# A change to a kernel

A Trainium2 kernel in raw Bass. Each change is traced through the code before it is run; then its result is given, and at the end why.

## The inputs

From the reference program:

~~~python
kernel_name = 'mk_flamingo_gated_d4_seqx_r4_61c94e'
~~~

The reference program's inputs, by name, type and shape:

~~~text
x: float32 [2, 1024, 256]
ctx_1024: float32 [2, 154, 256]
mask_BxS2_bk0: bool [2, 154]
g_xattn: float32 [4]
g_ffn: float32 [4]
L0_xattn_w_q: float32 [256, 256]
L0_xattn_w_k: float32 [256, 256]
L0_xattn_w_v: float32 [256, 256]
L0_ffn_Wr: float32 [256, 8]
L0_ffn_W1: float32 [8, 256, 1024]
L0_ffn_b1: float32 [8, 1024]
L0_ffn_W2: float32 [8, 1024, 256]
L0_ffn_b2: float32 [8, 256]
L1_xattn_ln_x_g: float32 [256]
L1_xattn_ln_x_b: float32 [256]
L1_xattn_ln_l_g: float32 [256]
L1_xattn_ln_l_b: float32 [256]
L1_xattn_q_gamma: float32 [64]
L1_xattn_k_gamma: float32 [64]
L1_xattn_W_q: float32 [256, 256]
L1_xattn_W_kv: float32 [256, 512]
L1_xattn_W_out: float32 [256, 256]
L1_xattn_b_out: float32 [256]
L1_ffn_W1: float32 [8, 256, 512]
L1_ffn_b1: float32 [8, 512]
L1_ffn_W3: float32 [8, 256, 512]
L1_ffn_b3: float32 [8, 512]
L1_ffn_W2: float32 [8, 512, 256]
L1_ffn_b2: float32 [8, 256]
L1_ffn_Wg: float32 [256, 8]
L1_ffn_bg: float32 [8]
L1_ffn_Wf: float32 [256, 256]
L1_ffn_bf: float32 [256]
L2_xattn_w_sim: float32 [768]
L2_xattn_b_sim: float32 [1]
L2_xattn_W_qv: float32 [1024, 256]
L2_xattn_b_qv: float32 [256]
L2_ffn_gate_w: float32 [8, 256]
L2_ffn_gate_b: float32 [8]
L2_ffn_rms_w: float32 [8]
L2_ffn_w1: float32 [8, 256, 512]
L2_ffn_b1: float32 [8, 512]
L2_ffn_w2: float32 [8, 512, 256]
L2_ffn_b2: float32 [8, 256]
L3_xattn_ln_g: float32 [256]
L3_xattn_ln_b: float32 [256]
L3_xattn_Wq: float32 [256, 1024]
L3_xattn_Wkv: float32 [256, 2048]
L3_xattn_Wm: float32 [256, 1024]
L3_xattn_Wo: float32 [1024, 256]
L3_xattn_bo: float32 [256]
L3_ffn_wg: float32 [32, 256]
L3_ffn_w1: float32 [32, 256, 256]
L3_ffn_w2: float32 [32, 256, 256]
L3_ffn_w3: float32 [32, 256, 256]
L3_ffn_sw1: float32 [256, 256]
L3_ffn_sw2: float32 [256, 256]
L3_ffn_sw3: float32 [256, 256]
~~~

## The kernel

This version passes the check below. Parts that the changes do not touch are left out, as marked.

~~~python
from contextlib import ExitStack, contextmanager
import concourse.bass as bass
from concourse import mybir
F32 = mybir.dt.float32
F32R = mybir.dt.float32r
I32 = mybir.dt.int32
U32 = mybir.dt.uint32
ALU = mybir.AluOpType
ACT = mybir.ActivationFunctionType
AX = mybir.AxisListType
P = 128
BATCH, SEQ, D = 2, 1024, 256
TOKENS = BATCH * SEQ
TILES = TOKENS // P
BATCH_TILES = SEQ // P
DC = D // P
# ... lines 17 to 22 left out
    def __init__(self, engine, sem, first=0):
        self.engine, self.sem, self.first, self.n = engine, sem, first, 0
# ... lines 25 to 38 left out
def inverse_root(dve, step, out, value, scale, eps, scratch):
    v, half = scratch
# ... lines 41 to 47 left out
def row_statistics(dve, chip, sem, first, source, twice=False):
# ... lines 49 to 55 left out
def aggregate(dve, sem, first, stats, mean, inv_std, small, twice=False):
# ... lines 57 to 62 left out
    step = Steps(dve, sem, first + 3)
# ... lines 64 to 80 left out
def turn_act(act, chip, s, psum, scale=None, bias=None):
# ... lines 82 to 96 left out
    def sb(name, shape, dtype=F32):
        return stack.enter_context(nc.sbuf_tensor(f"{stage}_{name}", shape, dtype))
# ... lines 99 to 101 left out
    def sem(name):
        semaphores.append(nc.alloc_semaphore(name=f"{stage}_{name}"))
        return semaphores[-1]
# ... lines 105 to 113 left out
        sb, _, _ = scope(nc, stack, "chip", clear=False)
        self.x = sb("x", [P, TILES, D])
        self.xt = sb("xt", [P, DC, TOKENS])
# ... lines 117 to 125 left out
        self.before = sb("before", [P, P])
        self.ident = sb("ident", [P, P])
        self.ones = sb("ones", [P, P])
        self.gates = sb("gates", [P, 8])
# ... lines 130 to 133 left out
        sb, psum, sem = scope(nc, stack, "setup")
# ... lines 135 to 177 left out
def l0_attention(nc, chip, I):
    with ExitStack() as stack:
        sb, psum, sem = scope(nc, stack, "l0a")
# ... lines 181 to 184 left out
        xt = sb("xt", [P, 2, DC, P])
# ... lines 186 to 350 left out
    step = 1 if ascending else -1
# ... lines 352 to 362 left out
        yield engine.snap(g, min_val=1, max_val=max_tiles)
# ... lines 364 to 384 left out
def invert_slots(pe, out, at_lane, values, ready=None):
# ... lines 386 to 389 left out
        ins = pe.matmul(out, at_lane[:, n, :], values[:, n, :], start=n == 0, stop=n == entries - 1)
# ... lines 391 to 422 left out
def l0_ffn(nc, chip, I):
    E, F = 8, 1024
    FC = F // P
# ... lines 426 to 428 left out
    SLOT_TILES = MAX_TILES + 3
    rows = nc.dram_tensor("l0f_rows", [TOKENS + P, D], F32, kind="Internal").ap()
    sums = nc.dram_tensor("l0f_sums", [TOKENS + P, D], F32, kind="Internal").ap()
    with ExitStack() as stack:
        sb, psum, sem = scope(nc, stack, "l0f")
# ... lines 434 to 447 left out
        at_lane = sb("at_lane", [P, TILES, P], F32R)
        spare, table = sb("spare", [P, SLOT_TILES]), sb("table", [P, SLOT_TILES], I32)
        in_index, out_index = sb("in_index", [P, 1], I32), sb("out_index", [P, 1], I32)
# ... lines 451 to 454 left out
        p_xt = psum("p_xt", [P, 512])
        p_hidden = psum("p_hidden", [P, HB, 512])
        p_y = psum("p_y", [P, 512])
# ... lines 458 to 463 left out
        all_stored, indexed, out_indexed, first_loaded, x_ready, taken, summed = sem("all_stored"), sem("indexed"), sem("out_indexed"), sem("first_loaded"), sem("x_ready"), sem("taken"), sem("summed")
# ... lines 465 to 592 left out
        def _(dve):
# ... lines 594 to 632 left out
            with dve.Fori(0, E) as e:
                with tiles_of_expert(dve, tile_counts, e, g, MAX_TILES) as at:
# ... lines 635 to 637 left out
                    dve.tensor_tensor(y_tile[:], p_y[:, 0:D], tile_of(b2, e), ALU.add).then_inc(y_kept, 1)
# ... lines 639 to 643 left out
def l1_ffn(nc, chip, I):
    E, F, K = 8, 512, 2
    FC = F // P
    MAX_TILES = K * TILES + E - 1
    SLOT_TILES = MAX_TILES + 3
    ENTRIES = K * TILES
    rows = nc.dram_tensor("l1f_rows", [TOKENS + P, D], F32, kind="Internal").ap()
    outs = nc.dram_tensor("l1f_outs", [K * TOKENS + P, D], F32, kind="Internal").ap()
    with ExitStack() as stack:
        sb, psum, sem = scope(nc, stack, "l1f")
# ... lines 654 to 670 left out
        at_lane = sb("at_lane", [P, ENTRIES, P], F32R)
        signed, distance, padding, second = (sb(n, [P, SLOT_TILES]) for n in ("signed", "distance", "padding", "second"))
        in_table, out_table = sb("in_table", [P, SLOT_TILES], I32), sb("out_table", [P, SLOT_TILES], I32)
        in_index, out_index = sb("in_index", [P, 1], I32), sb("out_index", [P, 1], I32)
# ... lines 675 to 680 left out
        p_xt = psum("p_xt", [P, 512])
        p_h = psum("p_h", [P, 4, 512])
        p_y = psum("p_y", [P, 512])
# ... lines 684 to 693 left out
        indexed, out_indexed, first_loaded, x_ready, taken, summed, out_placed = sem("indexed"), sem("out_indexed"), sem("first_loaded"), sem("x_ready"), sem("taken"), sem("summed"), sem("out_placed")
# ... lines 695 to 725 left out
        def _(pool):
# ... lines 727 to 735 left out
            pool.indirect_dma_start(x_tile[:], None, rows, bass.IndirectOffsetOnAxis(in_table[:, 0:1], 0)).then_inc(first_loaded, 16)
            pool.indirect_dma_start(x_land[:], None, rows, bass.IndirectOffsetOnAxis(in_table[:, 1:2], 0)).then_inc(x_loaded, 16)
            pool.wait_ge(placed, 1)
            later = pool.value_load(later_tiles[0:1, 0:1], min_val=1, max_val=MAX_TILES)
            def move_tile(at, first):
                pool.wait_ge(x_loaded, at * 16)
                pool.sem_inc(taken, 1)
                pool.tensor_copy(in_index[:], column(in_table, at + 1)).then_inc(indexed, 1)
                pool.wait_ge(x_turned, at)
                pool.sem_inc(taken, 1)
                pool.tensor_copy(x_tile[:], x_land[:]).then_inc(x_ready, 1)
                pool.wait_ge(indexed, at)
                pool.wait_ge(x_ready, at)
                pool.sem_inc(taken, 1)
                pool.indirect_dma_start(x_land[:], None, rows, bass.IndirectOffsetOnAxis(in_index[:], 0)).then_inc(x_loaded, 16)
# ... lines 751 to 754 left out
                pool.wait_ge(y_kept, at + 1)
                pool.wait_ge(out_indexed, at)
                pool.sem_inc(taken, 1)
                pool.indirect_dma_start(outs, bass.IndirectOffsetOnAxis(out_index[:], 0), y_tile[:], None).then_inc(y_stored, 16)
# ... lines 759 to 766 left out
            pool.wait_ge(x_loaded, done * 16)
# ... lines 768 to 770 left out
        def _(pe):
# ... lines 772 to 774 left out
            pe.transpose(p_y[:, 0:2 * E * FC], b13_rows[:], chip.ident[0:2 * E * FC, 0:2 * E * FC]).then_inc(b_turned, 1)
# ... lines 776 to 778 left out
            invert_slots(pe, p_route[:, 384:384 + SLOT_TILES], at_lane[:], of_token[:], lanes_shown).then_inc(inverted, 1)
            pe.sem_inc(h_done, 4)
            pe.sem_inc(y_done, 1)
            def turn_rows(landed, count):
# ... lines 783 to 785 left out
                ins.then_inc(x_turned, 1)
# ... lines 787 to 789 left out
            with pe.Fori(0, E // 2) as i:
                for u in range(2):
                    pe.wait_ge(w_loaded[u], i * 48 + 48)
                    pe.sem_inc(passed, 1)
                    with tiles_of_expert(pe, tile_counts, i * 2 + u, g, MAX_TILES) as at:
# ... lines 795 to 805 left out
                        pe.wait_ge(y_kept, at)
# ... lines 807 to 829 left out
        def _(act):
# ... lines 831 to 855 left out
            for t in range(TILES):
# ... lines 857 to 859 left out
                act.copy(mixed_t[:, t % 4, :], p_h[:, t % 2, 0:D]).then_inc(mixed_kept, 1)
        @block.vector
        def _(dve):
# ... lines 863 to 884 left out
            dve.tensor_copy(b13[:], p_y[:, 0:2 * E * FC]).then_inc(b_kept, 1)
# ... lines 886 to 905 left out
            dve.sem_inc(y_kept, 1)
# ... lines 907 to 909 left out
            def keep_turned(turnings):
                dve.wait_ge(x_turned, turnings)
                dve.tensor_copy(xt_tile[:], p_xt[:, 0:D]).then_inc(x_kept, 1)
# ... lines 913 to 917 left out
            with dve.Fori(0, E) as e:
                with tiles_of_expert(dve, tile_counts, e, g, MAX_TILES) as at:
                    dve.wait_ge(h_kept, at * 3)
                    for half in range(2):
                        dve.wait_ge(h_done, at * 4 + (2 * half + 1))
# ... lines 923 to 925 left out
                        dve.wait_ge(h_done, at * 4 + (2 * half + 2))
# ... lines 927 to 933 left out
                    dve.tensor_tensor(y_tile[:], p_y[:, 0:D], tile_of(b2, e), ALU.add).then_inc(y_kept, 1)
# ... lines 935 to 952 left out
def l2_attention(nc, chip, I):
    with ExitStack() as stack:
        sb, psum, sem = scope(nc, stack, "l2a")
# ... lines 956 to 989 left out
        def _(pe):
            pe.wait_ge(loaded, 48)
            pe.transpose(pa[:, 0, 0:6], wsim_rows[:], chip.ident[0:6, 0:6]).then_inc(wsim_turned, 1)
# ... lines 993 to 1092 left out
        def _(act):
            def keep(i):
                act.wait_ge(turned, i + 1)
                act.copy(columns_of(chip.xt, i), in_bank(pa[:, i % 2, :])).then_inc(xt_kept, 1)
# ... lines 1097 to 1107 left out
            for i in range(STEPS):
# ... lines 1109 to 1119 left out
                act.copy(columns_of(hq_t, i), in_bank(pd[:])).then_inc(hq_kept, 1)
# ... lines 1121 to 1134 left out
        def _(dve):
# ... lines 1136 to 1174 left out
            dve.tensor_scalar(b_qv[:], b_qv[:], chip.gates[:, 2:3], None, ALU.mult).then_inc(gb_made, 1)
# ... lines 1176 to 1209 left out
def l2_ffn(nc, chip, I):
    E, F = 8, 512
    FC = F // P
    BLOCK = 512
    BLOCKS = TOKENS // BLOCK
    with ExitStack() as stack:
        sb, psum, sem = scope(nc, stack, "l2f")
# ... lines 1217 to 1227 left out
        p_h, p_y, p_s = psum("p_h", [P, FC, 512]), psum("p_y", [P, 2, 512]), psum("p_s", [P, 2, 512])
        turn = TurnSemaphores(sem, "t")
        (loaded, gate_turned, gate_kept, norm_steps, routed, squared, exped, route_steps, h_done, h_kept, pair_kept, y_done, y_kept, added) = (
            sem(n) for n in ("loaded", "gate_turned", "gate_kept", "norm_steps", "routed", "squared", "exped", "route_steps",
                             "h_done", "h_kept", "pair_kept", "y_done", "y_kept", "added"))
        w_hi_made, w_lo_made, x_hi_made, x_lo_made, lo_made, passed = (sem(n) for n in ("w_hi_made", "w_lo_made", "x_hi_made", "x_lo_made", "lo_made", "passed"))
# ... lines 1234 to 1258 left out
        def _(pool):
            with pool.Fori(0, E // 2) as i:
                for u in range(2):
                    pool.wait_ge(w_loaded[u], i * 32 + 32)
                    pool.wait_ge(y_done, i * (4 * BLOCKS) + (2 * (u + 1) * BLOCKS + 1))
                    pool.sem_inc(passed, 1)
                    pool.tensor_copy(w_hi[:, u, :, :], w[:, u, :, :]).then_inc(w_hi_made, 1)
        @block.tensor
        def _(pe):
# ... lines 1268 to 1281 left out
            def run(i, more):
# ... lines 1283 to 1299 left out
                def multiply_out(n):
# ... lines 1301 to 1303 left out
                    for bank in range(2):
                        pe.wait_ge(y_kept, at * 2 + (bank + 1))
# ... lines 1306 to 1320 left out
        def _(act):
            turn_act(act, chip, turn, p_h)
            act.wait_ge(gate_kept, 3)
            for b in range(BLOCKS):
                tokens = slice(b * BLOCK, (b + 1) * BLOCK)
                act.wait_ge(turn.turned_read, 4 * (b + 1))
                act.copy(x_hi[:, :, tokens], chip.xt[:, :, tokens]).then_inc(x_hi_made, 1)
            act.sem_inc(h_kept, FC)
            with act.Fori(0, E // 2) as i:
                act.wait_ge(h_kept, i * (2 * BLOCKS * FC) + FC)
                act.copy(b1_pair[:], b1[:, bass.ds(i * (2 * FC), 2 * FC)]).then_inc(pair_kept, 1)
# ... lines 1332 to 1344 left out
        def _(dve):
# ... lines 1346 to 1374 left out
            dve.sem_inc(y_kept, 2)
            dve.sem_inc(lo_made, FC)
            def add_up(i, n):
                b = n % BLOCKS
                for bank in range(2):
                    dve.wait_ge(y_done, i * (4 * BLOCKS) + (2 * n + bank + 2 + 4 * BLOCKS))
                    part = y[:, b * 4 + 2 * bank:b * 4 + 2 * bank + 2, :].rearrange("p t d -> p (t d)")
                    dve.tensor_tensor(part, p_y[:, bank, :], part, ALU.add).then_inc(y_kept, 1)
# ... lines 1383 to 1424 left out
    row, rows = CHUNKS[c - BATCH_TILES]
# ... lines 1426 to 1447 left out
class Attention:
    def __init__(self, sb, psum, sem, projected, gate, split=False, out_t=None):
# ... lines 1450 to 1482 left out
        self.spread_done, self.ot_done, self.passed = sem("spread_done"), sem("ot_done"), sem("passed")
# ... lines 1484 to 1509 left out
def attention_prepare(pool, chip, a):
# ... lines 1511 to 1521 left out
    pool.tensor_scalar(a.minus[:], chip.ident[0:8, 0:8], -1.0, None, ALU.mult).then_inc(a.prepared, 1)
# ... lines 1523 to 1533 left out
        ins = pe.transpose(bank[0:8, 0:P], a.maxima[:, h * 8:h * 8 + 8], chip.ident[:])
# ... lines 1535 to 1541 left out
        ins = pe.matmul(bank[:, 0:D], a.out_t[:, 1 - u, t * P:(t + 1) * P], project.w_out(unit), start=True, stop=True)
# ... lines 1543 to 1547 left out
        ins = pe.matmul(bank[:, 0:D], a.out_t[:, u, t * P:(t + 1) * P], project.w_out(unit + 1), start=True, stop=True)
    else:
        ins = project.pe(pe, bank, name, unit, u)
# ... lines 1551 to 1563 left out
        at, end = c * BLOCK, min((c + 1) * BLOCK, KEYS)
        masked = mask is not None and c == 2
        ins = pe.matmul(banks[:, c, 0:end - at], lhs, a.k1[:, u, h, at:end], start=True, stop=not masked)
# ... lines 1567 to 1572 left out
    at = {}
# ... lines 1574 to 1577 left out
        at[name] = 14 + 2 * j
    at["nA"], at["nB"] = 24, 38
    for j, name in enumerate(LAST_OUT):
        at[name] = 28 + 2 * j
    for j, name in enumerate(OWN_FIRST):
        at[name] = 36 + j
    return at
def attention_pe(pe, chip, a, unit, u, uses, project, mask=None, following=True):
    slots = side_slots(bool(a.parts))
    pe.wait_ge(a.k_doubled, unit * 96 + 96)
    before = uses.read
# ... lines 1589 to 1594 left out
        row, rows = key_chunk(c)
# ... lines 1596 to 1609 left out
        row, rows = key_chunk(c)
# ... lines 1611 to 1624 left out
    for at in range(0, SLOTS_OF_UNIT, a.slots_together):
# ... lines 1626 to 1642 left out
        row, rows = key_chunk(c)
# ... lines 1644 to 1662 left out
def keep_group(act, a, unit, g):
    act.wait_ge(a.pv_done, unit * SLOTS_OF_UNIT + (10 * (g + 1) + a.pt_slots))
    act.wait_ge(a.ot_done, number(unit, g) + 1)
    act.copy(a.out[0:HEAD + 1, g % 2, :], a.o_bank[0:HEAD + 1, :]).then_inc(a.o_kept, 1)
def keep_part_act(act, a, uses, name, unit, u):
# ... lines 1668 to 1680 left out
    for h in range(2):
        hi, _ = head_rows(h)
        act.copy(to[hi, u, h, columns], bank[hi, 0:columns.stop - columns.start]).then_inc(a.hi_kept, 1)
# ... lines 1684 to 1709 left out
        ins = dve.tensor_tensor(out, bank[hi, 0:columns.stop - columns.start], source[hi, u, h, columns].bitcast(F32), ALU.subtract)
# ... lines 1711 to 1720 left out
def attention_dve(dve, chip, a, unit, u, uses, project, following=True):
# ... lines 1722 to 1755 left out
def scale_group(pool, a, k, g, parity):
    pool.wait_ge(a.ot_done, k + 2)
    pool.wait_ge(a.returned, k * 16 + 16)
    pool.sem_inc(a.passed, 1)
    pool.partition_broadcast(a.shared[0:HEAD, :], a.inverse[:], channels=HEAD).then_inc(a.spread_done, 1)
    pool.wait_ge(a.spread_done, k + 2)
    pool.sem_inc(a.passed, 1)
# ... lines 1763 to 1769 left out
def attention_sync(sp, a, unit, u, following=True, extra=None):
# ... lines 1771 to 1784 left out
        ins = act.copy(a.out[HEAD:HEAD + 1, 1, n * P:(n + 1) * P], chip.ones[HEAD:HEAD + 1, :])
# ... lines 1786 to 1804 left out
def first_maxima_pe(pe, chip, a, project, mask=None):
# ... lines 1806 to 1835 left out
def l1_attention(nc, chip, I):
    PAIRS = 2
    INNER = 2 * HEAD * PAIRS
    HEADS = 2 * PAIRS
    CT = 2 * BATCH
    SCALE = HEAD ** -0.5
    OFF = 1e30
    with ExitStack() as kept_stack:
        sb, _, sem = scope(nc, kept_stack, "l1a")
# ... lines 1845 to 1852 left out
        with ExitStack() as stack:
# ... lines 1854 to 1861 left out
            sums, inv, half, value = (sb(n, [P, TILES + CT, 2 * HEADS]) for n in ("sums", "inv", "half", "value"))
# ... lines 1863 to 1899 left out
            def _(pe):
                pe.wait_ge(loaded, LOADED)
                pe.transpose(pt[:, 0, 0:10], rows_in[:], chip.ident[0:10, 0:10]).then_inc(rows_turned, 1)
# ... lines 1903 to 1956 left out
            def _(act):
                act.wait_ge(rows_turned, 1)
                act.copy(columns[:], pt[:, 0, 0:10]).then_inc(rows_kept, 1)
# ... lines 1960 to 1962 left out
                for b in range(BATCH):
                    for c, (row, rows) in enumerate(CHUNKS):
                        act.copy(mask_columns[0:rows, 2 * b + c:2 * b + c + 1], pc[0:rows, 0, 2 * b + c:2 * b + c + 1]).then_inc(mask_kept, 1)
# ... lines 1966 to 1973 left out
                def keep_tile(n):
# ... lines 1975 to 1977 left out
                    act.copy(qk[0:rows, t, first:2 * INNER], pq[0:rows, bank, first:2 * INNER]).then_inc(qk_kept, 1)
# ... lines 1979 to 1981 left out
                    act.copy(v_all[0:rows, t, :], pv[0:rows, bank, 0:INNER]).then_inc(v_kept, 1)
# ... lines 1983 to 2002 left out
            def _(dve):
# ... lines 2004 to 2006 left out
                dve.tensor_scalar(gb[:], gb[:], chip.gates[:, 1:2], None, ALU.mult).then_inc(gb_made, 1)
# ... lines 2008 to 2049 left out
        with ExitStack() as stack:
            sb, psum, sem = scope(nc, stack, "l1a2")
            a = Attention(sb, psum, sem, projected=False, gate=chip.gates[:, 1:2],
# ... lines 2053 to 2061 left out
            def keep_hi_act(act, unit, u, n):
                if 2 <= n < 7:
                    name = Q_PARTS[n - 2]
                    to = a.q1 if name[0] == "q" else a.k1
                    for h in range(2):
                        hi, _ = head_rows(h)
                        act.copy(to[hi, u, h, part_columns(name)], source_of(name, unit // 2, u)[hi]).then_inc(a.hi_kept, 1)
# ... lines 2069 to 2133 left out
def l3_attention(nc, chip, I):
    PAIRS = 8
    INNER = 2 * HEAD * PAIRS
    SCALE = HEAD ** -0.5
    with ExitStack() as stack:
        sb, psum, sem = scope(nc, stack, "l3a")
# ... lines 2140 to 2143 left out
        a = Attention(sb, psum, sem, projected=True, gate=chip.gates[:, 3:4], split=True)
# ... lines 2145 to 2148 left out
        def load_weights(sp, pair):
            for k, (name, at) in enumerate((("L3_xattn_Wq", 0), ("L3_xattn_Wkv", 0), ("L3_xattn_Wkv", INNER), ("L3_xattn_Wm", 0))):
                sp.dma_start(w[:, k, :, :], I[name].rearrange("(c p) n -> p c n", p=P)[:, :, bass.ds(pair * P + at, P)]).then_inc(w_loaded, 16)
        def load_w_out(sp, pair):
            sp.dma_start(wo[:], I["L3_xattn_Wo"][bass.ds(pair * P, P), :]).then_inc(wo_loaded, 16)
# ... lines 2154 to 2211 left out
        def _(pe):
            pe.sem_inc(a.pv_done, a.pt_slots)
            pe.wait_ge(loaded, 48)
            pe.transpose(a.side[:, 0, 0:2 * DC], ln_rows[:], chip.ident[0:2 * DC, 0:2 * DC]).then_inc(ln_turned, 1)
# ... lines 2216 to 2225 left out
        def _(act):
            attention_start_act(act, chip, a)
            act.wait_ge(ln_turned, 1)
            act.copy(ln[:], a.side[:, 0, 0:2 * DC]).then_inc(ln_kept, 1)
# ... lines 2230 to 2236 left out
        def _(dve):
# ... lines 2238 to 2249 left out
            for name in OWN_LAST:
                add_output(dve, chip, a, a.epilogue(BATCH * PAIRS - 1), name, 1)
        @block.gpsimd
        def _(pool):
# ... lines 2254 to 2259 left out
            attention_units(pool, PAIRS, lambda unit, u, following: attention_pool(pool, a, unit, u))
            attention_end(None, None, pool, a, BATCH * PAIRS - 1)
def l3_ffn(nc, chip, I, out):
    E, F, K = 32, 256, 4
    G, KEPT_GROUPS = 8, 4
# ... lines 2265 to 2271 stand in the diff
    FAR = 65536.0
    TAKEN, NEVER = -4.0, -9.0
    TOKEN_AT, WEIGHTS_AT, ROW = D, D + 4, D + 4 + E
    rows = nc.dram_tensor("l3f_rows", [TOKENS + PIECE_COLUMNS * P, ROW], F32, kind="Internal").ap()
    sums = nc.dram_tensor("l3f_sums", [TOKENS + PIECE_COLUMNS * P, D], F32, kind="Internal").ap()
    with ExitStack() as stack:
        sb, psum, sem = scope(nc, stack, "l3f")
        wg_rows, wg = sb("wg_rows", [E, D]), sb("wg", [P, DC, E])
        sw1, sw3, sw2 = sb("sw1", [P, DC, F]), sb("sw3", [P, DC, F]), sb("sw2", [P, FC, D])
        w1, w3, w2 = sb("w1", [P, 2, DC, F]), sb("w3", [P, 2, DC, F]), sb("w2", [P, 2, FC, D])
        empty = sb("empty", [P, PIECE_COLUMNS, ROW])
        x_ext = sb("x_ext", [P, TILES, ROW])
# ... lines 2284 to 2290 left out
        best, total = sb("best", [P, TILES]), sb("total", [P, TILES])
        slot, lane, column_of = (sb(n, [P, TILES, K], I32) for n in ("slot", "lane", "column_of"))
        lanes, columns, ids, own = sb("lanes", [P, P], I32), sb("columns", [P, TABLE], I32), sb("ids", [P, TILES]), sb("own", [P, TABLE])
# ... lines 2294 to 2304 stand in the diff
         route_steps, rows_kept, columns_shown, tokens_shown, lanes_shown, inverted, tabled, indexed, z_done,
         z_silu_kept, z_kept, z_out, z_added, x_turned, xt_kept, h_done, silu_kept, h_kept, y_done, y_kept, y_free,
         summed, based, copied, meta_kept, weighed, probs_kept, taken) = (sem(n) for n in (
            "loaded", "s_loaded", "zeroed", "constants", "norm_steps", "wg_turned", "wg_kept", "routed", "exped",
            "chose", "ranked", "route_steps", "rows_kept", "columns_shown", "tokens_shown", "lanes_shown", "inverted",
            "tabled", "indexed", "z_done", "z_silu_kept", "z_kept", "z_out", "z_added", "x_turned", "xt_kept",
            "h_done", "silu_kept", "h_kept", "y_done", "y_kept", "y_free", "summed", "based", "copied", "meta_kept",
# ... lines 2312 to 2317 stand in the diff
                sp.dma_start(w[:, u, :, :], expert(I[name], e).rearrange("(c p) f -> p c f", p=P)).then_inc(w_loaded[u], 16)
        def experts(engine, run):
            with engine.Fori(0, E // 2 - 1) as i:
# ... lines 2321 to 2325 left out
        def _(sp):
            sp.dma_start(wg_rows[:], I["L3_ffn_wg"]).then_inc(loaded, 16)
            for w, name in ((sw1, "L3_ffn_sw1"), (sw3, "L3_ffn_sw3"), (sw2, "L3_ffn_sw2")):
# ... lines 2329 to 2334 left out
            sp.wait_ge(turn.staged, TILES)
            sp.wait_ge(weighed, 3)
            sp.wait_ge(constants, 8)
# ... lines 2338 to 2344 stand in the diff
                    sp.wait_ge(y_done, e * 3 + 4)
                    load_expert(sp, e + 2, u)
            experts(sp, run)
# ... lines 2348 to 2352 left out
        def _(pool):
# ... lines 2354 to 2357 left out
            pool.iota(empty[:, :, TOKEN_AT], [[P, PIECE_COLUMNS]], base=TOKENS, channel_multiplier=1, **iota).then_inc(zeroed, 1)
            pool.iota(restart[:], [[0, E], [1, TILES]], base=0, channel_multiplier=0, **iota).then_inc(constants, 1)
            pool.iota(bases[:], [[PIECE_COLUMNS * P, E], [0, TILES]], base=1, channel_multiplier=0, **iota).then_inc(constants, 1)
            table_constants(pool, constants, lanes[:], columns[:], ids[:])
            pool.iota(own[:], [[0, E], [P, PIECE_COLUMNS]], base=0, channel_multiplier=1, **iota).then_inc(constants, 1)
            pool.memset(x_ext[:, :, TOKEN_AT:WEIGHTS_AT], 0.0).then_inc(constants, 1)
            pool.wait_ge(constants, 7)
            pool.iota(x_ext[:, :, TOKEN_AT], [[P, TILES]], base=0, channel_multiplier=1, **iota).then_inc(constants, 1)
            pool.memset(groups[:, :, G:G + K], NEVER).then_inc(constants, 1)
            pool.memset(open_scores[:, :, E:E + K], NEVER).then_inc(constants, 1)
            pool.wait_ge(weighed, 1)
            pool.tensor_tensor(probs[:], probs[:], chosen[:], ALU.mult).then_inc(weighed, 1)
# ... lines 2370 to 2382 stand in the diff
                    pool.wait_ge(indexed, e + 1)
                    pool.sem_inc(taken, 1)
                    fetch(u)
# ... lines 2386 to 2388 left out
                pool.wait_ge(meta_kept, e + 1)
                pool.wait_ge(y_kept, e * 3 + 4)
                pool.sem_inc(taken, 1)
                for j, (at, n) in enumerate(PIECES):
                    pool.indirect_dma_start(sums, bass.IndirectOffsetOnAxis(token_index[0:n, u, j:j + 1], 0), y_rows[0:n, u, j, :], None,
# ... lines 2394 to 2402 left out
        def _(pe):
# ... lines 2404 to 2415 left out
            for t in range(TILES):
                pe.wait_ge(turn.turned_read, t + 1)
                for c in range(DC):
                    ins = pe.matmul(p_y[:, 1, t * E:(t + 1) * E], chip.xt[:, c, t * P:(t + 1) * P], wg[:, c, :],
                                    start=c == 0, stop=c == DC - 1)
            ins.then_inc(routed, 1)
            def shared_hidden(b):
                if b >= 1:
                    pe.wait_ge(z_kept, b * FC)
                for f in range(FC):
                    for k, w in ((0, sw1), (2, sw3)):
                        for c in range(DC):
                            ins = pe.matmul(p_h[:, k + f, :], w[:, c, f * P:(f + 1) * P], chip.xt[:, c, b * 512:(b + 1) * 512],
                                            start=c == 0, stop=c == DC - 1)
# ... lines 2430 to 2442 stand in the diff
            shared_out(0)
            pe.wait_ge(chose, 1)
            rhs = chosen[:].rearrange("p t e -> p e t")
            pe.matmul(p_y[:, 0, :].rearrange("p (e t) -> p e t", e=E), chip.before[:], rhs, start=True, stop=True)
            pe.matmul(p_y[:, 1, :].rearrange("p (e t) -> p e t", e=E), chip.ones[:], rhs, start=True, stop=True).then_inc(ranked, 1)
# ... lines 2448 to 2450 left out
            for n in range(ENTRIES):
                if n % TABLE_CHUNK == 0:
                    pe.wait_ge(lanes_shown, n // TABLE_CHUNK + 1)
                if n % COLUMN_CHUNK == 0:
                    pe.wait_ge(tokens_shown, (n + COLUMN_CHUNK) // K)
                ins = pe.matmul(p_y[:, 0, 0:TABLE], at_lane[:, n, :], of_token[:, n, :], start=n == 0, stop=n == ENTRIES - 1)
            ins.then_inc(inverted, 1)
            shared_out(2)
# ... lines 2459 to 2469 stand in the diff
                pe.wait_ge(xt_kept, e * DC + (DC + 1))
                pe.wait_ge(h_kept, e * FC + 1)
                for f in range(FC):
                    for k, w in ((0, w1), (2, w3)):
                        for c in range(DC):
                            ins = pe.matmul(p_h[:, k + f, 0:CAP], w[:, u, c, f * P:(f + 1) * P], xt[:, u, c, :],
                                            start=c == 0, stop=c == DC - 1)
                    ins.then_inc(h_done, 1)
                if more or u == 0:
                    turn_rows(e + 1, 1 - u, i + u)
                pe.wait_ge(y_kept, e * 3 + 1)
                for f, j in ((0, 0), (0, 2), (1, 0), (1, 2), (0, 1), (1, 1)):
                    at, n = PIECES[j]
                    pe.wait_ge(h_kept, e * FC + (f + 2))
                    ins = pe.matmul(p_y[0:n, j // 2, j % 2 * D:j % 2 * D + D], hidden[:, f, at:at + n], w2[:, u, f, :],
# ... lines 2485 to 2491 stand in the diff
        @block.scalar
        def _(act):
# ... lines 2494 to 2497 left out
            act.copy(probs[:], scores[:]).then_inc(probs_kept, 1)
# ... lines 2499 to 2506 left out
            for t in range(TILES):
                if t % (COLUMN_CHUNK // K) == 0:
                    act.wait_ge(columns_shown, t // (COLUMN_CHUNK // K) + 1)
# ... lines 2510 to 2513 left out
            def run(e, u, i, more):
                for f in range(FC):
# ... lines 2516 to 2521 stand in the diff
            row_statistics(dve, chip, norm_steps, 0, chip.x)
            dve.wait_ge(wg_turned, 1)
            dve.tensor_copy(wg[:], p_y[:, 0, 0:DC * E].rearrange("p (c e) -> p c e", c=DC)).then_inc(wg_kept, 1)
# ... lines 2525 to 2529 left out
            p_logits = p_y[:, 1, :].rearrange("p (t e) -> p t e", e=E)
# ... lines 2531 to 2546 left out
                step(ins)
            def shared_mult(b):
# ... lines 2549 to 2561 stand in the diff
            step(dve.tensor_tensor(open_scores[:, :, 0:E].rearrange("p t (g n) -> p t g n", g=G), scores[:].rearrange("p t (g n) -> p t g n", g=G),
# ... lines 2563 to 2569 stand in the diff
            step(dve.tensor_scalar(total[:], total[:], 1e-9, None, ALU.add))
# ... lines 2571 to 2576 stand in the diff
            step(dve.tensor_scalar(upto[:], rank[:], float(CAP), FAR, ALU.is_ge, ALU.mult))
            step(dve.tensor_tensor(rank[:], rank[:], upto[:], ALU.add))
            step(dve.tensor_tensor(rank[:], rank[:], bases[:], ALU.add))
# ... lines 2580 to 2588 left out
            for n in range(0, ENTRIES, COLUMN_CHUNK):
                dve.tensor_tensor(of_token[:, n:n + COLUMN_CHUNK, :], spread(flat_column[:, n:n + COLUMN_CHUNK], TABLE),
                                  columns[:].unsqueeze(1).to_broadcast([P, COLUMN_CHUNK, TABLE]), ALU.is_equal).then_inc(columns_shown, 1)
# ... lines 2592 to 2604 stand in the diff
            shared_add(3)
            def keep_xt(e, u):
                dve.wait_ge(x_turned, e + 1)
                for c in range(DC):
                    dve.tensor_copy(xt[:, u, c, :], p_xt[:, c, 0:CAP]).then_inc(xt_kept, 1)
# ... lines 2610 to 2622 stand in the diff
                    dve.wait_ge(y_done, e * 3 + 1)
                    dve.tensor_tensor(hidden[:, f, :], silu[:, f, :], p_h[:, 2 + f, 0:CAP], ALU.mult).then_inc(h_kept, 1)
                if more or u == 0:
                    keep_xt(e + 1, 1 - u)
                dve.wait_ge(y_free, e + 1)
# ... lines 2628 to 2634 stand in the diff
                                      ).then_inc(y_kept, 1)
                if more or u == 0:
                    keep_meta(e + 1, 1 - u, e + 2)
            step(dve.memset(table[:, TABLE:], TOKENS))
            for counted in (xt_kept, h_kept, y_kept):
# ... lines 2640 to 2645 left out
        chip = Chip(nc, stack)
# ... lines 2647 to 2660 left out
    arrays, I = {}, {}
# ... lines 2662 to 2664 left out
        I[name] = nc.dram_tensor(f"in_{name}", a.shape, mybir.dt.from_np(a.dtype), kind="ExternalInput").ap()
# ... lines 2666 to 2669 left out
~~~

## The check

Each version is built for the chip and then run in the instruction-level simulator with its race detector on. The run must end, and the outputs must be finite and agree with the reference within bounds. A version can fail by a data race, a semaphore race, a deadlock, NaN or inf, wrong values, a read of memory that it has not written, or a refusal by the build. The simulator fills memory that was never written with NaN and refuses most reads of bytes that still belong to an earlier tile.

## Change 1, to the kernel above

~~~diff
--- before.py
+++ after.py
@@ -2265,7 +2265,9 @@
     FC = F // P
     CAP = TOKENS * K * 5 // (E * 4)
     PIECES = ((0, P), (P, P), (2 * P, CAP - 2 * P))
-    PIECE_COLUMNS = len(PIECES)
+    PIECE_COLUMNS, WHOLE = len(PIECES), 2
+    REST = PIECES[WHOLE][1]
+    PAIRS, AT_ONCE = E // 2, 4
     TABLE = E * PIECE_COLUMNS
     ENTRIES = TILES * K
     COLUMN_CHUNK = 16
@@ -2294,11 +2296,14 @@
         of_token = sb("of_token", [P, ENTRIES, TABLE], F32R)
         at_lane = sb("at_lane", [P, ENTRIES, P], F32R)
         spare, table = sb("spare", [P, TABLE]), sb("table", [P, TABLE + 2 * PIECE_COLUMNS], I32)
-        in_index = sb("in_index", [P, 2, PIECE_COLUMNS], I32)
-        token_index, row_weight = sb("token_index", [P, 2, 3], I32), sb("row_weight", [P, 2, 3])
+        in_index, rest_index = sb("in_index", [P, 2, WHOLE], I32), sb("rest_index", [P, PAIRS], I32)
+        rest_weight, rest_tile = sb("rest_weight", [REST, 2, PAIRS]), sb("rest_tile", [P, D])
+        token_index, row_weight = sb("token_index", [P, 2, PIECE_COLUMNS], I32), sb("row_weight", [P, 2, WHOLE])
         z_silu, z_hidden = (chip.xn[:, n:n + 4, :].rearrange("p (f a) d -> p f (a d)", f=FC) for n in (0, 4))
-        x_rows, xt = sb("x_rows", [P, 2, 3, ROW]), sb("xt", [P, 2, DC, CAP])
+        x_rows, xt = sb("x_rows", [P, 2, WHOLE, ROW]), sb("xt", [P, 2, DC, CAP])
         silu, hidden, y_rows = sb("silu", [P, FC, CAP]), sb("hidden", [P, FC, CAP]), sb("y_rows", [P, 2, 3, D])
+        rest_flat = at_lane[:].bitcast(F32).rearrange("p n l -> p (n l)")[:, 0:PAIRS * ROW]
+        rest_rows = rest_flat.rearrange("p (i r) -> p i r", r=ROW)
         p_xt, p_h, p_y = psum("p_xt", [P, DC, 512]), psum("p_h", [P, 4, 512]), psum("p_y", [P, 2, 512])
         turn = TurnSemaphores(sem, "t")
         (loaded, s_loaded, zeroed, constants, norm_steps, wg_turned, wg_kept, routed, exped, chose, ranked,
@@ -2312,6 +2317,8 @@
             "weighed", "probs_kept", "taken"))
         w_loaded = [sem("w_loaded0"), sem("w_loaded1")]
         x_loaded = [sem("x_loaded0"), sem("x_loaded1")]
+        rest_loaded = [sem(f"rest_loaded{q}") for q in range(PAIRS // AT_ONCE)]
+        rest_indexed, rest_weighed, rest_ready, rest_kept, passed = sem("rest_indexed"), sem("rest_weighed"), sem("rest_ready"), sem("rest_kept"), sem("passed")
         block = stack.enter_context(nc.Block())
         def load_expert(sp, e, u):
             for w, name, inner in ((w1, "L3_ffn_w1", DC), (w3, "L3_ffn_w3", DC), (w2, "L3_ffn_w2", FC)):
@@ -2338,7 +2345,7 @@
             for q in range(4):
                 sp.dma_start(rows[4 * q * P:4 * (q + 1) * P, :].rearrange("(t p) d -> p t d", p=P), x_ext[:, 4 * q:4 * (q + 1), :]
                              ).then_inc(rows_kept, 16)
-            sp.wait_ge(z_added, TILES)
+            sp.wait_ge(z_added, TILES // 2)
             sp.dma_start(sums[0:TOKENS, :].rearrange("(t p) d -> p t d", p=P), chip.x[:]).then_inc(based, 16)
             def run(e, u, i, more):
                 if more:
@@ -2370,13 +2377,34 @@
             pool.wait_ge(weighed, 2)
             pool.tensor_tensor(x_ext[:, :, WEIGHTS_AT:ROW], probs[:], spread(total[:], E), ALU.mult).then_inc(weighed, 1)
             def fetch(u):
-                for j, (at, n) in enumerate(PIECES):
-                    pool.indirect_dma_start(x_rows[0:n, u, j, :], None, rows, bass.IndirectOffsetOnAxis(in_index[0:n, u, j:j + 1], 0)
+                for j in range(WHOLE):
+                    pool.indirect_dma_start(x_rows[:, u, j, :], None, rows, bass.IndirectOffsetOnAxis(in_index[:, u, j:j + 1], 0)
                                             ).then_inc(x_loaded[u], 16)
+            def fetch_rests(q):
+                for i in range(q * AT_ONCE, (q + 1) * AT_ONCE):
+                    pool.indirect_dma_start(rest_rows[:, i, :], None, rows, bass.IndirectOffsetOnAxis(rest_index[:, i:i + 1], 0)
+                                            ).then_inc(rest_loaded[q], 16)
+            def weigh_rests(q):
+                pool.wait_ge(rest_loaded[q], 16 * AT_ONCE)
+                for i in range(q * AT_ONCE, (q + 1) * AT_ONCE):
+                    for u in range(2):
+                        at = WEIGHTS_AT + 2 * i + u
+                        pool.tensor_copy(rest_weight[:, u, i:i + 1], rest_rows[u * REST:(u + 1) * REST, i, at:at + 1]).then_inc(rest_weighed, 1)
+                pool.wait_ge(rest_weighed, 2 * AT_ONCE * (q + 1))
+                pool.sem_inc(rest_ready, AT_ONCE)
             pool.wait_ge(rows_kept, 80)
             pool.wait_ge(tabled, 1)
+            last_of = table[:, 0:TABLE].rearrange("p (i u j) -> p i u j", u=2, j=PIECE_COLUMNS)
+            for u in range(2):
+                pool.tensor_copy(rest_index[u * REST:(u + 1) * REST, :], last_of[0:REST, :, u, WHOLE]).then_inc(rest_indexed, 1)
             for u in range(2):
                 fetch(u)
+            pool.wait_ge(rest_indexed, 2)
+            fetch_rests(0)
+            for q in range(PAIRS // AT_ONCE):
+                if q + 1 < PAIRS // AT_ONCE:
+                    fetch_rests(q + 1)
+                weigh_rests(q)
             pool.wait_ge(based, 32)
             def run(e, u, more, first=False):
                 if more:
@@ -2430,13 +2458,13 @@
                     ins.then_inc(z_done, 1)
             def shared_out(b):
                 pe.wait_ge(z_kept, (b + 1) * FC)
-                for t in range(4):
-                    at = 4 * b + t
-                    if at >= 2:
-                        pe.wait_ge(z_added, at - 1)
-                    for f in range(FC):
-                        ins = pe.matmul(p_xt[:, t % 2, 0:D], z_hidden[:, f, t * P:(t + 1) * P], sw2[:, f, :],
-                                        start=f == 0, stop=f == FC - 1)
+                for half in range(2):
+                    if b >= 1:
+                        pe.wait_ge(z_added, 2 * b - 1 + half)
+                    for t in (2 * half, 2 * half + 1):
+                        for f in range(FC):
+                            ins = pe.matmul(p_xt[:, half, t % 2 * D:(t % 2 + 1) * D], z_hidden[:, f, t * P:(t + 1) * P], sw2[:, f, :],
+                                            start=f == 0, stop=f == FC - 1)
                     ins.then_inc(z_out, 1)
             pe.wait_ge(s_loaded, 48)
             shared_hidden(0)
@@ -2459,11 +2487,16 @@
             shared_hidden(3)
             shared_out(3)
             def turn_rows(e, u, i):
-                pe.wait_ge(x_loaded[u], i * 48 + 48)
+                pe.wait_ge(x_loaded[u], i * (16 * WHOLE) + 16 * WHOLE)
+                pe.wait_ge(rest_kept, i + 1)
+                pe.sem_inc(passed, 1)
                 pe.wait_ge(xt_kept, e * DC + 1)
+                rest = slice(u * REST, (u + 1) * REST)
                 for c in range(DC):
-                    for j, (at, n) in enumerate(PIECES):
-                        ins = pe.transpose(p_xt[:, c, at:at + n], x_rows[0:n, u, j, c * P:(c + 1) * P], chip.ident[0:n, 0:n])
+                    for j, (at, n) in enumerate(PIECES[0:WHOLE]):
+                        pe.transpose(p_xt[:, c, at:at + n], x_rows[:, u, j, c * P:(c + 1) * P], chip.ident[:])
+                    at, n = PIECES[WHOLE]
+                    ins = pe.transpose(p_xt[:, c, at:at + n], rest_tile[rest, c * P:(c + 1) * P], chip.ident[rest, rest])
                 ins.then_inc(x_turned, 1)
             def run(e, u, i, more):
                 pe.wait_ge(w_loaded[u], i * 48 + 48)
@@ -2485,7 +2518,7 @@
                                     start=f == 0, stop=f == FC - 1)
                     if f == FC - 1:
                         ins.then_inc(y_done, 1)
-            pe.wait_ge(z_added, TILES)
+            pe.wait_ge(z_added, TILES // 2)
             pe.sem_inc(y_done, 1)
             turn_rows(0, 0, 0)
             experts(pe, run)
@@ -2516,6 +2549,13 @@
                     act.wait_ge(h_done, e * FC + (f + 1))
                     act.wait_ge(h_kept, e * FC + 1)
                     act.activation(silu[:, f, :], p_h[:, f, 0:CAP], ACT.Silu).then_inc(silu_kept, 1)
+                if more and u == 0:
+                    act.wait_ge(x_turned, e + 2)
+                    act.wait_ge(rest_ready, i + 2)
+                    act.sem_inc(passed, 1)
+                    act.copy(rest_tile[:], rest_flat[:, bass.ds((i + 1) * ROW, D)]).then_inc(rest_kept, 1)
+            act.wait_ge(rest_ready, 1)
+            act.copy(rest_tile[:], rest_rows[:, 0, 0:D]).then_inc(rest_kept, 1)
             experts(act, run)
         @block.vector
         def _(dve):
@@ -2549,13 +2589,13 @@
                 for f in range(FC):
                     dve.wait_ge(z_silu_kept, b * FC + f + 1)
                     if b >= 1:
-                        dve.wait_ge(z_out, 4 * b)
+                        dve.wait_ge(z_out, 2 * b)
                     dve.tensor_tensor(z_hidden[:, f, :], z_silu[:, f, :], p_h[:, 2 + f, :], ALU.mult).then_inc(z_kept, 1)
             def shared_add(b):
-                for t in range(4 * b, 4 * b + 4):
-                    dve.wait_ge(z_out, t + 1)
-                    dve.scalar_tensor_tensor(chip.x[:, t, :], p_xt[:, t % 2, 0:D], chip.gates[:, 7:8], chip.x[:, t, :],
-                                             ALU.mult, ALU.add).then_inc(z_added, 1)
+                for half in range(2):
+                    two = chip.x[:, 4 * b + 2 * half:4 * b + 2 * half + 2, :].rearrange("p t d -> p (t d)")
+                    dve.wait_ge(z_out, 2 * b + half + 1)
+                    dve.scalar_tensor_tensor(two, p_xt[:, half, :], chip.gates[:, 7:8], two, ALU.mult, ALU.add).then_inc(z_added, 1)
             step(dve.tensor_reduce(groups[:, :, 0:G], scores[:].rearrange("p t (g n) -> p t g n", g=G), AX.X, ALU.max))
             take_largest(largest_groups, groups, G, left_groups)
             step(dve.tensor_scalar(closed[:], left_groups[:, :, 0:G], 0.0, 2.0, ALU.is_ge, ALU.mult))
@@ -2563,7 +2603,6 @@
                                    closed[:].unsqueeze(3).to_broadcast([P, TILES, G, E // G]), ALU.subtract))
             shared_mult(0)
             take_largest(largest_scores, open_scores, E, left_scores)
-            shared_add(0)
             step(dve.tensor_scalar(chosen[:], left_scores[:, :, 0:E], TAKEN, None, ALU.is_le))
             dve.sem_inc(chose, 1)
             step(dve.tensor_reduce(total[:], largest_scores[:, :, 0:K], AX.X, ALU.add))
@@ -2571,6 +2610,7 @@
             step(dve.reciprocal(total[:], total[:]))
             step(dve.tensor_scalar(total[:], total[:], chip.gates[:, 7:8], None, ALU.mult))
             dve.sem_inc(weighed, 1)
+            shared_add(0)
             dve.wait_ge(ranked, 1)
             within, tile_total = (p_y[:, n, :].rearrange("p (e t) -> p e t", e=E) for n in range(2))
             ranks_dve(dve, step, rank[:], upto[:], within, tile_total, restart[:])
@@ -2592,13 +2632,12 @@
                 for m in range(n, n + COLUMN_CHUNK, TABLE_CHUNK):
                     dve.tensor_tensor(at_lane[:, m:m + TABLE_CHUNK, :], spread(flat_lane[:, m:m + TABLE_CHUNK], P),
                                       lanes[:].unsqueeze(1).to_broadcast([P, TABLE_CHUNK, P]), ALU.is_equal).then_inc(lanes_shown, 1)
-                if n == COLUMN_CHUNK:
-                    shared_add(1)
+            shared_add(1)
             shared_mult(2)
             dve.wait_ge(inverted, 1)
             step(dve.scalar_tensor_tensor(spare[:], p_y[:, 0, 0:TABLE], 0.0, own[:], ALU.is_equal, ALU.mult))
             step(dve.scalar_tensor_tensor(table[:, 0:TABLE], p_y[:, 0, 0:TABLE], float(TOKENS), spare[:], ALU.add, ALU.add))
-            step(dve.tensor_copy(in_index[:].rearrange("p u j -> p (u j)"), table[:, 0:2 * PIECE_COLUMNS]))
+            step(dve.tensor_copy(in_index[:], table[:, 0:2 * PIECE_COLUMNS].rearrange("p (u j) -> p u j", u=2)[:, :, 0:WHOLE]))
             dve.sem_inc(tabled, 1)
             shared_add(2)
             shared_mult(3)
@@ -2610,13 +2649,10 @@
             def keep_meta(e, u, free):
                 dve.wait_ge(x_turned, e + 1)
                 dve.wait_ge(y_free, free)
-                rows = PIECES[2][1]
                 of_expert = bass.ds(e + WEIGHTS_AT, 1)
-                dve.tensor_copy(token_index[:, u, 0:2], x_rows[:, u, 0:2, TOKEN_AT])
-                dve.tensor_copy(token_index[0:rows, u, 2:3], x_rows[0:rows, u, 2, TOKEN_AT:TOKEN_AT + 1])
-                dve.tensor_copy(row_weight[:, u, 0:2], x_rows[:, u, 0:2, of_expert].rearrange("p j a -> p (j a)"))
-                dve.tensor_copy(row_weight[0:rows, u, 2:3], x_rows[0:rows, u, 2, of_expert]).then_inc(meta_kept, 1)
-                dve.tensor_copy(in_index[:, u, :], table[:, bass.ds((e + 2) * PIECE_COLUMNS, PIECE_COLUMNS)]).then_inc(indexed, 1)
+                dve.tensor_copy(token_index[:, u, :], table[:, bass.ds(e * PIECE_COLUMNS, PIECE_COLUMNS)])
+                dve.tensor_copy(row_weight[:, u, :], x_rows[:, u, :, of_expert].rearrange("p j a -> p (j a)")).then_inc(meta_kept, 1)
+                dve.tensor_copy(in_index[:, u, :], table[:, bass.ds((e + 2) * PIECE_COLUMNS, WHOLE)]).then_inc(indexed, 1)
             def run(e, u, i, more):
                 for f in range(FC):
                     dve.wait_ge(silu_kept, e * FC + (f + 1))
@@ -2628,7 +2664,9 @@
                 dve.wait_ge(y_done, e * 3 + 3)
                 rows = PIECES[2][1]
                 dve.wait_ge(meta_kept, e + 1)
-                dve.tensor_scalar(y_rows[0:rows, u, 2, :], p_y[0:rows, 1, 0:D], row_weight[0:rows, u, 2:3], None, ALU.mult).then_inc(y_kept, 1)
+                dve.wait_ge(rest_ready, i + 1)
+                dve.sem_inc(passed, 1)
+                dve.tensor_scalar(y_rows[0:rows, u, 2, :], p_y[0:rows, 1, 0:D], rest_weight[:, u, bass.ds(i, 1)], None, ALU.mult).then_inc(y_kept, 1)
                 dve.wait_ge(y_done, e * 3 + 4)
                 for j in range(2):
                     dve.tensor_scalar(y_rows[:, u, j, :], p_y[:, 0, j * D:(j + 1) * D], row_weight[:, u, j:j + 1], None, ALU.mult
~~~

### Trace

1. Hunks in order.
   - Constants: WHOLE=2, REST, PAIRS, AT_ONCE.
   - Buffers: `in_index` narrowed; `rest_index`, `rest_weight`, `rest_tile` new; `row_weight` and `x_rows` narrowed; `rest_flat`/`rest_rows` alias `at_lane`.
   - Semaphores: four `rest_loaded`, and `rest_indexed`, `rest_weighed`, `rest_ready`, `rest_kept`, `passed`.
   - sp: `z_added` target TILES//2.
   - pool: `fetch` over two pieces, `fetch_rests`, `weigh_rests`, prologue.
   - pe: `shared_out` by halves of two tiles, `turn_rows`, final `z_added` wait.
   - act: copies into `rest_tile`.
   - dve: `z_out` wait, `shared_add` by pairs of tiles, `shared_add(0)` and `shared_add(1)` moved later, `in_index` copy, `keep_meta`, rest weight as scalar.

2. Numbers. CAP = 2048*4*5/128 = 320, so the pieces are 128, 128, 64. REST=64, TABLE=96, ROW=256+4+32=292, PAIRS=16, AT_ONCE=4. `at_lane` has 64*128=8192 words per partition; `rest_flat` takes 16*292=4672, so it fits. `x_rows` shrinks by 2336 bytes per partition and `rest_tile` adds 1024; the other new buffers are small.

3. Can rest rows land on `at_lane` while the inversion reads it? The last matmul of the chain raises `inverted`; dve does `dve.wait_ge(inverted, 1)`, builds `table` by `step`, then raises `tabled`; pool does `pool.wait_ge(tabled, 1)` before any rest fetch. All `at_lane` writes precede the matmuls through `lanes_shown`. The order is complete. The float32 view has the same word size as F32R, and the F32R matmuls consume only the dve-made contents.

4. Rest indices. `last_of` views 96 columns as (16,2,3). For u=1, i=3, partition 64+p receives `table[p, 7*3+2]`, column 23, the third piece of expert 7. Ranks 256..319 sit in partitions 0..63 of that column, so `0:REST` is correct. Both halves are written, then `rest_indexed` is awaited to 2 before `fetch_rests(0)`. That wait matters because the Trainium skill's GPSIMD page says Pool order alone does not order different cores.

5. Rest loads. Each `rest_loaded[q]` gets four DMAs, 64 in all, and the wait is 64: the full total. `weigh_rests(0)` raises `rest_weighed` 8 times and waits 8; q=1 waits 16; q=3 waits 32. Then `rest_ready` becomes 4, 8, 12, 16. For i=3,u=1 the weight column is 260+7=267, expert 7's weight, taken from partitions 64..127 into `rest_weight[0:64,1,3]`. All 32 columns get written. The last q has no further fetch, so no missing semaphore is indexed.

6. `rest_tile` handover. Initially act waits `rest_ready` 1, copies pair 0, and `rest_kept`=1. `turn_rows(0,0,0)` waits 1. In `run(0,0,0)` pe turns expert 1 with i+u=0, again needing 1. Act waits `x_turned` 2, so both transposes that read pair 0 are done, then copies pair 1 and `rest_kept`=2. `run(1,1,0)` turns expert 2 with index 1, needing 2. Middle, e=14,i=7: act waits `x_turned` 16 and `rest_ready` 9, copies from 8*292. Last copy: i=14 waits `x_turned` 30 and `rest_ready` 16, copying columns 4380..4635, within 4672. The final pair only turns expert 31, from tile 15. Nothing overwrites early.

7. Could act block in a cycle there? It has already issued both SiLUs of e. Pe's turn of e+1 needs x loads, the already kept rest tile, and `xt_kept` for e, made by dve earlier. None needs act's later work. Pool finishes all rest work before `based`, without needing act's expert loop or its `rest_tile` copies. The possible cycle does not exist.

8. Transpose operands. For u=1, `rest_tile[64:128, ...]` and `ident[64:128,64:128]` both start at partition 64, a legal row position, and that diagonal block is an identity. Output is 64 columns at 256..319 of one bank. Do two row tiles collide in a bank? The other two transposes there use all 128 rows, so within one `turn_rows` call only one small row tile appears per bank, and the next call first waits `xt_kept`, which dve raises after `x_turned`. A transpose clearing bits leaves data intact, as the PSUM page states.

9. Main x fetch. Two DMAs give 32 per turn; turn i waits 32i+32: 32, 64, last 512. `keep_meta` still waits `x_turned`, reads weights, and raises `indexed` before the next fetch. The removed reads of `x_rows` piece 2 have no remaining consumer.

10. Do `token_index` values from `table` equal the former ones? A filled slot gives the token, the row number where its own id is stored. An empty slot gives 2048 + 128j + p through `own`; `empty` stores that id from its iota. The values agree. For e=31 columns are 93..95, and the next index read is 99..100 of 102, in the memset tail. `free` still guards in-flight scatters. The I32-to-I32 copy is legal.

11. Rest weight as scalar: `rest_weight[:, u, ds(i,1)]` is [64,1] starting at partition 0, beside `p_y[0:64]`. Dve waits `rest_ready` i+1: at i=4 value 5 is met at 8, after pairs 4..7 are written. Sound.

12. Shared expert. `shared_out(b)` half 0 writes bank 0, two tiles in columns 0:256 and 256:512; half 1 bank 1. Each group closes before the next start flag, so clearing bits harms nothing. Waits for b=1: `z_added` 1 and 2; b=3: 5 and 6, exactly the previous add of the same bank. Dve waits `z_out` 2b+half+1; `shared_mult(b)` waits 2b, all reads of old `z_hidden`. Total `z_added` is 8 = TILES//2. The add covers tiles 4b+2half and the next, matching the columns.

13. Moved adds. `shared_out(0)` needs no `z_added`, so pe reaches `chose` and `ranked`. `shared_add(0)` comes before the `ranked` wait and needs only `z_out` 2. `shared_add(1)` leaves the middle of the table loop, so pe's wait for `lanes_shown` is released no later on that account. `shared_out(2)` follows the inversion; the add and `shared_mult(2)` precede dve's `inverted` wait. The exact calls at 2448 to 2450 are left out, but every printed dependency remains satisfiable.

14. Forecast: no printed fault is found. The riskiest access is act rewriting `rest_tile` under pe's transposes, closed by `act.wait_ge(x_turned, e + 2)`; the alias on `at_lane` is closed by `tabled`. A small doubt remains over builder treatment of the F32R alias.

Verdict before the run: it passes the check (chance of passing: 84 in 100).

### Result

The version failed with a data race.

~~~text
RaceCondition: Serialization hazard (Pool instruction with Q7 core 4 reading SBUF partitions 64-79 then Pool instruction with Q7 core 0 reading SBUF partitions 64-79): the earlier instruction completes at semaphore $147 >= 64 and engine Pool has only waited for $147 >= 0 when the current instruction issues; two Q7 cores both reading, or both writing, the same 16 SBUF partitions at the same time can corrupt data and hang the Pool engine (seen on trn2 hardware). Make the Pool engine wait for the earlier instruction's completion before it issues the current one.
Earlier instruction:
I-17046 :  PL DMACopy out=[dt.float32@l3f_at_lane_set+2044:[[8192, 128], [1, 292]]] in=[dt.float32@l3f_rows_set:[[292, 2432], [1, 292]], dt.int32@l3f_rest_index_set+7:[[16, 128], [1, 1]], R[Pool_last_index_17044]] queue=qPoolDynamic mode=Copy oob_is_err=True cce_op=AluOpType.bypass single_packet=False ant_dge_precooked=False  update:S[l3f_rest_loaded1]+=16
Current instruction:
I-17049 :  PL TensorCopy out=[dt.float32@l3f_rest_weight_set+16:[[32, 64], [1, 1]]] in=[dt.float32@l3f_at_lane_set+524549:[[8192, 64], [1, 1]]]  update:S[l3f_rest_weighed]++1
~~~

## Trying a fix

The earlier instruction is the last gather of `fetch_rests(1)`: output offset 2044 is 7*292 and index column 7, so i=7. Its core 4 reads `rest_index` on partitions 64-79. It completes at `rest_loaded[1]` 64, and Pool has waited for 0 of that. The current instruction is `weigh_rests(0)` with i=0, u=1: offset 524549 is 64*8192+261. The copy's input starts at partition 64, so its core 0 reads 64-79. Change 1 set this off by calling `fetch_rests(q + 1)` before `weigh_rests(q)`. In `fetch(u)` core 4 reads `in_index` too, and Pool has no wait on `x_loaded` itself before weighing, but the message names only the gather on `rest_loaded1`. One repair is to leave no gather unfinished when a Pool copy starts at partition 64. Weighing each group before fetching the next, after waiting for the four whole-piece gathers, keeps the buffers and the counts.

~~~diff
--- before.py
+++ after.py
@@ -2402,8 +2402,10 @@
             pool.wait_ge(rest_indexed, 2)
             fetch_rests(0)
+            for u in range(2):
+                pool.wait_ge(x_loaded[u], 16 * WHOLE)
             for q in range(PAIRS // AT_ONCE):
+                weigh_rests(q)
                 if q + 1 < PAIRS // AT_ONCE:
                     fetch_rests(q + 1)
-                weigh_rests(q)
             pool.wait_ge(based, 32)
             def run(e, u, more, first=False):
~~~

Both `x_loaded` semaphores reach 32 from two gathers each, and `rest_loaded[q]` reaches 64, before any copy of that group. `weigh_rests(q)` ends by waiting for its own copies, so the next gathers meet none in flight. The early gathers need nothing from other engines, so the added waits cannot close a cycle, and later `x_loaded` increments follow them in Pool order. The remaining risk is a later fault in the expert loop that this one hid. Chance of passing: 84 in 100.

The patched version passed the check.

The pass confirms that the reported overlap is gone, and the patched version was not run on a chip. It cures the fault, since no gather of any group is left unfinished when a copy starts at partition 64. It gives up the overlap of `fetch_rests(q + 1)` with the weighing of group q. No run tested the two `x_loaded` waits apart from the reordering, so nothing here shows that they are needed.

## Why change 1 failed

The rule comes from the message: two Q7 cores must not both read, or both write, the same 16 partitions at once, so Pool has to wait for the earlier instruction first. That the two reads change nothing, and take different bytes, does not lift it.

Before the change, `keep_meta` took the third piece's weights on VectorE, so no printed Pool compute read started at partition 64 beside a gather. The hazard is real on trn2, where it can corrupt data and hang Pool.

The trace in hindsight. Step 5 counted rightly but stopped too early. It took `pool.wait_ge(rest_loaded[q], 16 * AT_ONCE)` as "the full total", which it is for group q, and did not ask about group q + 1, whose gathers Pool had already issued. The step also noted that the u=1 weight is "taken from partitions 64..127" without asking which core reads them.

Step 4 used the GPSIMD rule for a write followed by a read, but no step checked reads against reads core by core. Listing each Pool compute operand that starts above partition 0, beside every Pool DMA not yet waited for, would have shown the pair. The same listing shows the two `fetch(u)` calls, for which the patched version adds the `x_loaded` waits.

Step 14's "no printed fault is found" was false, since both instructions of the pair are printed in the diff. It called the `rest_tile` rewrite the riskiest access and left its doubt on the F32R alias, neither of which failed. Step 3's order through `inverted` and `tabled`, and step 6's through `x_turned`, hold.

To carry over. When a change adds or moves a Pool instruction, and one of its operands or of those still unwaited starts above partition 0, map the cores of each compute operand from its start. Compare them with every Pool instruction still unwaited, DMA or compute, reads against reads and writes against writes included. A full wait on one group's semaphore says nothing of the group prefetched just before it.
